# A change to a kernel

A Trainium2 kernel in Tile for eight cores. Each change is traced through the code before it is run; then its result is given, and at the end why.

## The inputs

From the reference program:

~~~python
kernel_name = 'mk_sandwich_d1_jaxref_r8_e8132b'
~~~

The reference program's inputs, by name, type and shape, before any split over the cores:

~~~text
L0_attn_hidden_states: bfloat16 [2, 512, 512]
L0_attn_in_proj_w: bfloat16 [18560, 512]
L0_attn_conv_w: bfloat16 [10240, 1, 4]
L0_attn_conv_b: bfloat16 [10240]
L0_attn_dt_bias: bfloat16 [128]
L0_attn_A_log: bfloat16 [128]
L0_attn_D: bfloat16 [128]
L0_attn_norm_w: bfloat16 [8192]
L0_attn_out_proj_w: bfloat16 [512, 8192]
L0_ffn_base_W: bfloat16 [512, 512]
L0_ffn_gate_W: bfloat16 [28, 512]
L0_ffn_lora_A: bfloat16 [28, 8, 512]
L0_ffn_lora_B: bfloat16 [28, 512, 8]
~~~

## The kernel

This version passes the check below. Parts that the changes do not touch are left out, as marked.

~~~python
import concourse.bass as bass
import concourse.tile as tile
from concourse import mybir
ALL = ("core_a", "core_b", "hbm")
BF = mybir.dt.bfloat16
F32 = mybir.dt.float32
U32 = mybir.dt.uint32
AF = mybir.ActivationFunctionType
OP = mybir.AluOpType
GROUPS = [list(range(8))]
def input_shard_spec():
    return {
        "L0_attn_dt_bias": (ALL,),
        "L0_attn_A_log": (ALL,),
        "L0_attn_D": (ALL,),
        "L0_attn_norm_w": (ALL,),
        "L0_attn_out_proj_w": (None, ALL),
    }
def kernel(tc: tile.TileContext, ins: dict, outs: list) -> None:
    nc = tc.nc
    out = outs[0]
    x_in = ins["L0_attn_hidden_states"]
    W = ins["L0_attn_in_proj_w"]
    conv_w = ins["L0_attn_conv_w"]
    conv_b = ins["L0_attn_conv_b"]
    V, S, G, T, Y = nc.vector, nc.scalar, nc.gpsimd, nc.tensor, nc.sync
    EPS = 1e-5
    PE_CONV = {(0, 6), (0, 7), (0, 8), (0, 9), (1, 7), (1, 8), (1, 9)}
    ET = mybir.EngineType
    RS512 = 512.0 ** -0.5
    with (
        tc.sbuf_pool(name="const", bufs=1) as cp,
        tc.sbuf_pool(name="work", bufs=2) as wp,
# ... lines 34 to 38 left out
    ):
        pid = Y.partition_id()
        xt = [cp.tile([128, 4, 512], BF, name=f"xt{b}") for b in range(2)]
        def load_x(b, t0, n):
            S.dma_start(
                out=xt[b][:, t0 : t0 + n, :],
                in_=x_in[b, 128 * t0 : 128 * (t0 + n), :].rearrange("(t p) f -> p t f", p=128),
            )
        alog_bf = cp.tile([128, 16], BF, name="alog_bf")
        dtb_bf = cp.tile([128, 16], BF, name="dtb_bf")
        load_x(0, 0, 2)
        load_x(0, 2, 2)
        load_x(1, 0, 2)
        load_x(1, 2, 2)
        WTdt = cp.tile([128, 4, 16], BF, name="WTdt")
        WTbc = cp.tile([128, 4, 256], BF, name="WTbc")
        WTx = cp.tile([128, 4, 1024], BF, name="WTx")
        WTg = cp.tile([128, 4, 1024], BF, name="WTg")
        def load_wg(q):
            Y.dma_start_transpose(
                out=WTg[:, :, 256 * q : 256 * q + 256],
                in_=W[bass.ds(pid * 1024 + 256 * q, 256), :],
            )
        load_wg(0)
        load_wg(1)
        load_wg(2)
        load_wg(3)
        Y.dma_start(out=alog_bf[:], in_=ins["L0_attn_A_log"][:].partition_broadcast(128))
        Y.dma_start(out=dtb_bf[:], in_=ins["L0_attn_dt_bias"][:].partition_broadcast(128))
        Y.dma_start_transpose(out=WTbc[:, :, 0:128], in_=W[bass.ds(pid * 128 + 16384, 128), :])
        Y.dma_start_transpose(out=WTbc[:, :, 128:256], in_=W[bass.ds(pid * 128 + 17408, 128), :])
        Y.dma_start_transpose(out=WTdt[:], in_=W[bass.ds(pid * 16 + 18432, 16), :])
        cw_bf = cp.tile([128, 10, 4], BF, name="cw_bf")
        cb_bf = cp.tile([128, 10], BF, name="cb_bf")
        Y.dma_start(out=cw_bf[:, 8, :], in_=conv_w[bass.ds(pid * 128 + 8192, 128), 0, :])
        Y.dma_start(out=cw_bf[:, 9, :], in_=conv_w[bass.ds(pid * 128 + 9216, 128), 0, :])
        Y.dma_start(
            out=cw_bf[:, 0:8, :],
            in_=conv_w[bass.ds(pid * 1024, 1024), 0, :].rearrange("(c p) k -> p c k", p=128),
        )
        with nc.allow_non_contiguous_dma(reason="small per-channel vectors"):
            Y.dma_start(out=cb_bf[:, 8:9], in_=conv_b[bass.ds(pid * 128 + 8192, 128)].unsqueeze(1))
            Y.dma_start(out=cb_bf[:, 9:10], in_=conv_b[bass.ds(pid * 128 + 9216, 128)].unsqueeze(1))
            Y.dma_start(
                out=cb_bf[:, 0:8],
                in_=conv_b[bass.ds(pid * 1024, 1024)].rearrange("(c p) -> p c", p=128),
            )
        for q in range(4):
            Y.dma_start_transpose(
                out=WTx[:, :, 256 * q : 256 * q + 256],
                in_=W[bass.ds(pid * 1024 + (8192 + 256 * q), 256), :],
            )
        ones = cp.tile([128, 128], BF, name="ones")
        ident = cp.tile([128, 128], BF, name="ident")
        Um = cp.tile([128, 128], BF, name="Um")
        SL = cp.tile([128, 128], BF, name="SL")
        V.memset(ones[:], 1.0)
        mhalf = cp.tile([128, 4], F32, name="mhalf")
        V.memset(mhalf[:], -0.5)
        one_c = cp.tile([128, 1], F32, name="one_c")
        V.memset(one_c[:], 1.0)
        G.affine_select(out=ident[:], in_=ones[:], pattern=[[1, 128]], base=0, channel_multiplier=-1,
                        compare_op=OP.is_equal, fill=0.0)
        def rpow(dst, ms_ap, eps):
            p, n = dst.shape[0], dst.shape[1]
            tmp = wp.tile([128, 4], F32, name="rs_tmp", tag="rs_tmp")
            G.tensor_scalar(out=tmp[:p, 0:n], in0=ms_ap, scalar1=eps, scalar2=None, op0=OP.add)
            G.tensor_tensor(out=dst, in0=tmp[:p, 0:n], in1=mhalf[:p, 0:n], op=OP.pow)
        xT = [cp.tile([128, 4, 512], BF, name=f"xT{b}") for b in range(2)]
        ln_mv, ln_rs = {}, {}
        def ln_stats(b, ts):
            mv = cp.tile([128, len(ts), 2], F32, name=f"ln_mv{b}{ts[0]}")
            rs = cp.tile([128, len(ts)], F32, name=f"ln_rs{b}{ts[0]}")
            for u, t in enumerate(ts):
                st = wp.tile([128, 6], F32, name="ln_st", tag="ln_st")
                V.bn_stats(out=st[:], in_=xt[b][:, t, :])
                V.bn_aggr(out=mv[:, u, :], in_=st[:])
                ln_mv[b, t], ln_rs[b, t] = mv[:, u, :], rs[:, u : u + 1]
            rpow(rs[:], mv[:, :, 1], EPS)
        xh_t = {}
        def ln_norm(b, t):
            xh = wp.tile([128, 512], BF, name="xh", tag="xh")
            V.tensor_scalar(out=xh[:], in0=xt[b][:, t, :], scalar1=ln_mv[b, t][:, 0:1], scalar2=ln_rs[b, t],
                            op0=OP.subtract, op1=OP.mult)
            xh_t[b, t] = xh
        def ln_T(b, t, dve_evac=False):
            xh = xh_t[b, t]
            ps = psA.tile([128, 4, 128], BF, name="ps_xT", tag="A")
            for k in range(4):
                T.transpose(ps[:, k, :], xh[:, 128 * k : 128 * k + 128], ident[:])
            if dve_evac:
                V.tensor_copy(out=xT[b][:, :, 128 * t : 128 * t + 128], in_=ps[:])
            else:
                S.activation(xT[b][:, :, 128 * t : 128 * t + 128], ps[:], AF.Copy)
        cw = cp.tile([128, 10, 4], F32, name="cw")
        cb = cp.tile([128, 10], F32, name="cb")
        dtb = cp.tile([128, 16], F32, name="dtb")
        negA = cp.tile([128, 16], F32, name="negA")
        D_f = cp.tile([128, 8], F32, name="D_f")
        nw = cp.tile([128, 8], F32, name="nw")
        D_bf = cp.tile([128, 8], BF, name="D_bf")
        nw_bf = cp.tile([128, 8], BF, name="nw_bf")
        diag = {}
        for ct in range(6, 10):
            diag[ct] = cp.tile([128, 4, 128], BF, name=f"diag{ct}")
        def make_diag(ct):
            G.affine_select(out=diag[ct][:], in_=cw[:, ct, :].unsqueeze(2).to_broadcast([128, 4, 128]),
                            pattern=[[0, 4], [1, 128]], base=0, channel_multiplier=-1, compare_op=OP.is_equal, fill=0.0)
        z = w1.tile([128, 8, 16], F32, name="dt_z")
        nz = w1.tile([128, 8, 16], F32, name="dt_nz")
        dtl = w1.tile([128, 8, 16], F32, name="dt_l")
        dt = cp.tile([128, 8, 16], F32, name="dt")
        dtA = cp.tile([128, 8, 16], BF, name="dtA")
        ea = cp.tile([128, 3, 8, 16], F32, name="ea")
        wd = cp.tile([128, 8, 16], F32, name="wd")
        nUm = cp.tile([128, 128], BF, name="nUm")
        lsp = cp.tile([128, 2, 128], BF, name="lsp")
        sp = cp.tile([128, 3, 2, 128], BF, name="sp")
        rsd = w1.tile([128, 2, 128], F32, name="rsd")
        eaT = cp.tile([128, 128], BF, name="eaT")
# ... lines 159 to 161 left out
        FLOOR, BIG = -16.0, -29952.0
        dtAc = cp.tile([128, 128], BF, name="dtAc")
        Ll = cp.tile([128, 2, 8, 128], BF, name="Ll")
        Lr = cp.tile([128, 8, 4, 128], BF, name="Lr")
        hsel = cp.tile([128, 2], BF, name="hsel")
        rsel = cp.tile([128, 1], F32, name="rsel")
        def l_sel():
            idr = ident[:].rearrange("p (g r) -> p g r", r=32)
            with nc.allow_low_precision("sums of one 1 and zeros"):
                V.tensor_reduce(out=hsel[:], in_=idr[:, :, 4:10].rearrange("p g (c a) -> p c g a", c=2), op=OP.add,
                                axis=mybir.AxisListType.XY)
                V.tensor_reduce(out=rsel[:], in_=idr[:, :, 0:3], op=OP.add, axis=mybir.AxisListType.XY)
        def l_init():
            for g in range(4):
                r = slice(32 * g, 32 * g + 32)
                G.affine_select(out=Ll[r, 0, 0, :], in_=ones[r, :], pattern=[[1, 128]], base=54,
                                channel_multiplier=-6, compare_op=OP.is_ge, fill=0.0)
                G.affine_select(out=Ll[r, 0, 0, :], in_=Ll[r, 0, 0, :], pattern=[[-1, 128]], base=-49,
                                channel_multiplier=6, compare_op=OP.is_ge, fill=0.0)
                G.affine_select(out=Lr[r, 0, 0:2, :], in_=hsel[r, :].unsqueeze(2).to_broadcast([32, 2, 128]),
                                pattern=[[0, 2], [1, 128]], base=54, channel_multiplier=-6, compare_op=OP.is_ge,
                                fill=BIG)
        def l_rep1():
            V.tensor_scalar(out=Ll[:, 1, 0, :], in0=Ll[:, 0, 0, :], scalar1=rsel[:], scalar2=None, op0=OP.add)
            V.tensor_copy(out=Ll[:, 0, :, :], in_=Ll[:, 1, 0:1, :].to_broadcast([128, 8, 128]))
            V.tensor_copy(out=Ll[:, 1, 1:8, :], in_=Ll[:, 0, 1:8, :])
        def l_rep2():
            V.tensor_copy(out=Lr[:, 0, 2:4, :], in_=Lr[:, 0, 0:2, :])
            V.tensor_copy(out=Lr[:, 1:8, :, :], in_=Lr[:, 0:1, :, :].to_broadcast([128, 7, 4, 128]))
        def l_splits():
            V.tensor_copy(out=sp[:, 0, :, :], in_=psq_t[0][:, 0:2, :])
            V.tensor_tensor(out=rsd[:], in0=psq_t[0][:, 0:2, :], in1=sp[:, 0, :, :], op=OP.subtract)
            G.tensor_copy(out=sp[:, 1, :, :], in_=rsd[:])
            G.tensor_tensor(out=sp[:, 2, :, :], in0=rsd[:], in1=sp[:, 1, :, :], op=OP.subtract)
        def l_out():
            Y.dma_start(out=d_e.rearrange("t (h i) -> (t h) i", i=128), in_=eaT[:])
            Y.dma_start(out=d_c.rearrange("k p i -> p k i"), in_=sp[:, :, 0, :])
            for k in range(3):
                Y.dma_start(out=d_q[:, k, :, :].rearrange("h t j -> t h j"), in_=sp[:, k, 1, :])
        def l_in():
            for g in range(4):
                Y.dma_start(
                    out=Lr[32 * g : 32 * g + 3, 1:8, :, :].rearrange("k t h i -> k t (h i)"),
                    in_=d_c.rearrange("k (t g h) i -> g k t (h i)", g=4, h=4)[g, :, 1:8, :],
                )
                for u in range(2):
                    Y.dma_start(out=Ll[32 * g + 4 : 32 * g + 10, u, :, :].rearrange("r t j -> r (t j)"),
                                in_=d_q[4 * g + 2 * u : 4 * g + 2 * u + 2, :, :, :].rearrange("h k t j -> (h k) (t j)"))
        psq_t = {}
        def dt_mm():
            ps = psA.tile([128, 8, 16], F32, name="ps_dt", tag="A")
            for b in range(2):
                for t in range(4):
                    for k in range(4):
                        T.matmul(ps[:, 4 * b + t, :], lhsT=xT[b][:, k, 128 * t : 128 * t + 128], rhs=WTdt[:, k, :],
                                 start=(k == 0), stop=(k == 3))
            V.tensor_tensor(out=z[:], in0=ps[:], in1=dtb[:].unsqueeze(1).to_broadcast([128, 8, 16]), op=OP.add)
            V.scalar_tensor_tensor(out=nz[:], in0=z[:], scalar=-1.0, in1=z[:], op0=OP.mult, op1=OP.min)
        def dt_softplus():
            S.activation(nz[:], nz[:], AF.Exp)
            S.activation(dtl[:], nz[:], AF.Ln, bias=one_c[:])
        def dt_decay():
            V.scalar_tensor_tensor(out=dt[:], in0=z[:], scalar=0.0, in1=dtl[:], op0=OP.max, op1=OP.add)
            V.tensor_tensor(out=dtA[:], in0=dt[:], in1=negA[:].unsqueeze(1).to_broadcast([128, 8, 16]), op=OP.mult)
            V.tensor_scalar(out=nz[:], in0=dt[:], scalar1=1e-30, scalar2=None, op0=OP.max)
            S.activation(dtl[:], nz[:], AF.Ln)
            dl = dtl[:].rearrange("p a b -> p (a b)")
            G.tensor_copy(out=lsp[:, 0, :], in_=dl)
            G.tensor_tensor(out=lsp[:, 1, :], in0=dl, in1=lsp[:, 0, :], op=OP.subtract)
            V.tensor_scalar(out=dtAc[:], in0=dtA[:].rearrange("p a b -> p (a b)"), scalar1=FLOOR, scalar2=None,
                            op0=OP.max)
        def dt_cs():
            ps2 = psA.tile([128, 3, 128], F32, name="ps_cs", tag="A")
            for i, m in enumerate((Um, ones, SL)):
                T.matmul(ps2[:, i, :], lhsT=m[:], rhs=dtA[:].rearrange("p a b -> p (a b)"), start=True, stop=True)
            S.activation(ea[:].rearrange("p a b c -> p a (b c)"), ps2[:], AF.Exp)
            V.tensor_tensor(out=wd[:], in0=ea[:, 2, :, :], in1=dt[:], op=OP.mult)
            psq = psA.tile([128, 3, 128], F32, name="ps_q", tag="A")
            T.matmul(psq[:, 2, :], lhsT=dtA[:].rearrange("p a b -> p (a b)"), rhs=Um[:], start=True, stop=True)
            T.matmul(psq[:, 0, :], lhsT=dtAc[:], rhs=Um[:], start=True, stop=True)
            T.matmul(psq[:, 1, :], lhsT=dtAc[:], rhs=nUm[:], start=True, stop=False)
            T.matmul(psq[:, 1, :], lhsT=lsp[:, 0, :], rhs=ident[:], start=False, stop=False)
            T.matmul(psq[:, 1, :], lhsT=lsp[:, 1, :], rhs=ident[:], start=False, stop=True)
            S.activation(eaT[:], psq[:, 2, :], AF.Exp)
            psq_t[0] = psq
        xcm = [cp.tile([128, 10, 512], BF, name=f"xcm{b}") for b in range(2)]
        xtok = [cp.tile([128, 4, 1024], BF, name=f"xtok{b}") for b in range(2)]
        btok = [cp.tile([128, 4, 128], BF, name=f"btok{b}") for b in range(2)]
        NX = 4
        xraw = [cp.tile([128, 4 + 512], BF, name=f"xraw{i}") for i in range(NX)]
# ... lines 252 to 255 left out
        def flush(n=0):
            while len(pend) > n:
                pend.pop(0)()
        def x_done(b, ct):
            if ct < 8:
                Y.dma_start_transpose(out=xtok[b][:, :, 128 * ct : 128 * ct + 128], in_=xcm[b][:, ct, :])
            elif ct == 8:
                Y.dma_start_transpose(out=btok[b][:], in_=xcm[b][:, 8, :])
        last_taps = []
        def last_tap():
            if last_taps:
                last_taps.pop()()
        def proj_ct(b, ct, dve_first=False, dve_evac=False):
            ps = psA.tile([128, 512], F32, name="ps_x", tag="A")
            for k in range(4):
                w = WTx[:, k, 128 * ct : 128 * ct + 128] if ct < 8 else WTbc[:, k, 128 * (ct - 8) : 128 * (ct - 7)]
                T.matmul(ps[:], lhsT=w, rhs=xT[b][:, k, :], start=(k == 0), stop=(k == 3))
            if (b, ct) in PE_CONV:
                xr = xraw[cnt[0] % NX]
                cnt[0] += 1
                if dve_evac:
                    V.tensor_copy(out=xr[:, 4:], in_=ps[:])
                else:
                    S.activation(xr[:, 4:], ps[:], AF.Copy)
                def second():
                    ps2 = psA.tile([128, 512], F32, name="ps_c", tag="A")
                    for k in range(4):
                        T.matmul(ps2[:], lhsT=diag[ct][:, k, :], rhs=xr[:, 1 + k : 513 + k], start=(k == 0),
                                 stop=(k == 3))
                    S.activation(xcm[b][:, ct, :], ps2[:], AF.Silu, bias=cb[:, ct : ct + 1])
                    x_done(b, ct)
            else:
                acc = w4.tile([128, 512], F32, name="cacc", tag="cacc")
                if dve_first:
                    V.tensor_scalar(out=acc[:], in0=ps[:], scalar1=cw[:, ct, 3:4], scalar2=cb[:, ct : ct + 1],
                                    op0=OP.mult, op1=OP.add)
                else:
                    S.activation(acc[:], ps[:], AF.Identity, bias=cb[:, ct : ct + 1], scale=cw[:, ct, 3:4])
                def tap(k):
                    s = 3 - k
                    V.scalar_tensor_tensor(out=acc[:, s:], in0=ps[:, : 512 - s], scalar=cw[:, ct, k : k + 1],
                                           in1=acc[:, s:], op0=OP.mult, op1=OP.add)
                tap(2)
                last_tap()
                tap(1)
                last_taps.append(lambda: tap(0))
                mine = last_taps[0]
                def second():
                    if last_taps and last_taps[0] is mine:
                        last_tap()
                    S.activation(xcm[b][:, ct, :], acc[:], AF.Silu)
                    x_done(b, ct)
            pend.append(second)
        gt = [cp.tile([128, 4, 1024], BF, name=f"gt{b}") for b in range(2)]
        def proj_gate(b, t, h):
            ps = psA.tile([128, 512], F32, name="ps_g", tag="A")
            for k in range(4):
                T.matmul(ps[:], lhsT=xT[b][:, k, 128 * t : 128 * t + 128], rhs=WTg[:, k, 512 * h : 512 * h + 512],
                         start=(k == 0), stop=(k == 3))
            S.activation(gt[b][:, t, 512 * h : 512 * h + 512], ps[:], AF.Silu)
        diagD = cp.tile([128, 8, 128], BF, name="diagD")
        WoT = cp.tile([128, 8, 512], BF, name="WoT")
# ... lines 318 to 320 left out
        def make_R(i):
            b, t = bt(i)
            Rt[i] = wp.tile([128, 16, 128], BF, name="R", tag="M")
            G.affine_select(out=Rt[i][:], in_=dtA[:, i, :].unsqueeze(2).to_broadcast([128, 16, 128]),
                            pattern=[[0, 16], [1, 128]], base=0, channel_multiplier=-1, compare_op=OP.is_ge, fill=0.0)
        def xv(i):
            b, t = bt(i)
            return xtok[b][:, t, :].rearrange("p (h d) -> p h d", d=64)
        def make_xd(i, eng):
            xdt[i] = w3.tile([128, 16, 64], BF, name="xd", tag="xd")
            eng.tensor_tensor(out=xdt[i][:], in0=xv(i), in1=wd[:, i, :].unsqueeze(2).to_broadcast([128, 16, 64]),
                              op=OP.mult)
        def make_xs(i, eng):
            eng.tensor_tensor(out=xv(i), in0=xv(i), in1=dt[:, i, :].unsqueeze(2).to_broadcast([128, 16, 64]),
                              op=OP.mult)
        def make_dec(i):
            b, t = bt(i)
            if t in (1, 2):
                dect[i] = w1.tile([128, 1024], BF, name="dec", tag="dec")
                for h in range(2):
                    hs = slice(512 * h, 512 * h + 512)
                    G.tensor_tensor(out=dect[i][:, hs].rearrange("p (h d) -> p h d", d=64),
                                    in0=state[i - 1][:, hs].rearrange("p (h d) -> p h d", d=64),
                                    in1=ea[:, 1, i, 8 * h : 8 * h + 8].unsqueeze(2).to_broadcast([128, 8, 64]),
                                    op=OP.mult)
        def do_GT(i):
            b, t = bt(i)
            tok = slice(128 * t, 128 * t + 128)
            ps = psA.tile([128, 128], F32, name="ps_G", tag="A")
            T.matmul(ps[:], lhsT=xcm[b][:, 8, tok], rhs=xcm[b][:, 9, tok], start=True, stop=True)
            GTmt[i] = wp.tile([128, 128], BF, name="GTm", tag="GTm")
            V.tensor_tensor(out=GTmt[i][:], in0=ps[:], in1=Um[:], op=OP.mult)
            Mt[i] = wp.tile([128, 16, 128], BF, name="M", tag="M")
        def do_L0(i, q):
            ps = psA.tile([128, 4, 128], F32, name="ps_L", tag="A")
            T.matmul(ps[:], lhsT=SL[:], rhs=Rt[i][:, 4 * q : 4 * q + 4, :], start=True, stop=True)
            Lt[i, q] = ps
        def do_L(i):
            for g in range(4):
                Lt[i, g] = psA.tile([128, 4, 128], F32, name="ps_L", tag="A")
            for u in range(2):
                for g in range(4):
                    r = slice(32 * g, 32 * g + 32)
                    T.matmul(Lt[i, g][:, 2 * u : 2 * u + 2, :], lhsT=Ll[r, u, i, :], rhs=Lr[r, i, 2 * u : 2 * u + 2, :],
                             start=True, stop=True, tile_position=(32 * g, 0))
        Ls = {}
        def do_E(i, q):
            if i < 2:
                if q == 0:
                    both = wp.tile([128, 16, 128], BF, name="L0", tag="CE")
                    Ls[i, 0], Ls[i, 1] = both[:, 0:8, :], both[:, 8:16, :]
            elif q % 2 == 0:
                Ls[i, q // 2] = wp.tile([128, 8, 128], BF, name="L", tag="L")[:]
            d = 4 * (q % 2)
            S.activation(Ls[i, q // 2][:, d : d + 4, :], Lt[i, q][:], AF.Exp)
        def do_M(i, j):
            src = Ls[i, j]
            V.tensor_tensor(out=Mt[i][:, 8 * j : 8 * j + 8, :], in0=src,
                            in1=GTmt[i][:].unsqueeze(1).to_broadcast([128, 8, 128]), op=OP.mult)
        eaB, CEt = {}, {}
        def load_eaB(i):
            k = len(eaB) % 2
            eaB[i] = WTg[:, :, 512 * k : 512 * k + 512]
            Y.dma_start(out=eaB[i], in_=d_e[i, :].rearrange("(q c) -> q c", q=4).partition_broadcast(128))
        def do_CE(i, lo, hi, eng):
# ... lines 386 to 388 left out
            if i not in CEt:
                CEt[i] = wp.tile([128, 16, 128], BF, name="CE", tag="CE")
# ... lines 391 to 396 left out
        def do_s(i, h):
            b, t = bt(i)
            if t == 3:
                return
            ps = psA.tile([128, 512], F32, name="ps_s", tag="A")
            T.matmul(ps[:], lhsT=btok[b][:, t, :], rhs=xdt[i][:, 8 * h : 8 * h + 8, :], start=True, stop=True)
            pss_t[i, h] = ps
        def do_Sn(i, h):
# ... lines 405 to 407 left out
            if h == 0:
                state[i] = wp.tile([128, 1024], BF, name="Sn", tag="Sn")
# ... lines 410 to 415 left out
        def do_y(i, h):
            b, t = bt(i)
            tok = slice(128 * t, 128 * t + 128)
            ps = psA.tile([128, 512], F32, name="ps_y", tag="A")
# ... lines 420 to 433 left out
        def do_v(i, h):
            b, t = bt(i)
            if h == 0:
                vt[i] = wp.tile([128, 1024], BF, name="v", tag="v")
            V.tensor_tensor(out=vt[i][:, 512 * h : 512 * h + 512], in0=psy_t[i, h][:],
                            in1=gt[b][:, t, 512 * h : 512 * h + 512], op=OP.mult)
        pst_t = {}
        def do_T(i):
            if i < 4:
                vTt[i] = wp.tile([128, 8, 128], BF, name="vT", tag="vT")
                Y.dma_start_transpose(out=vTt[i][:], in_=vt[i][:])
                return
            ps = psA.tile([128, 8, 128], BF, name="ps_t", tag="A")
            for c in range(8):
                T.transpose(ps[:, c, :], vt[i][:, 128 * c : 128 * c + 128], ident[:])
            pst_t[i] = ps
            vTt[i] = wp.tile([128, 8, 128], BF, name="vT", tag="vT")
        def do_evac(i):
            if i < 4:
                return
            S.activation(vTt[i][:], pst_t[i][:], AF.Copy)
        def do_T_half(i, h):
            if h == 0:
                vTt[i] = wp.tile([128, 8, 128], BF, name="vT", tag="vT")
            ps = psA.tile([128, 4, 128], BF, name="ps_t", tag="A")
            for c in range(4):
                T.transpose(ps[:, c, :], vt[i][:, 512 * h + 128 * c : 512 * h + 128 * c + 128], ident[:])
            if h == 0:
                S.activation(vTt[i][:, 0:4, :], ps[:], AF.Copy)
            else:
                V.tensor_copy(out=vTt[i][:, 4:8, :], in_=ps[:])
        ss_t = {}
        def do_sq(i):
            ss_t[i] = wp.tile([128, 1], F32, name="ss", tag="ss")
            sq = w1.tile([128, 1024], BF, name="sq", tag="sq")
            S.activation(sq[:], vt[i][:], AF.Square, scale=1.0 / 32.0, accum_out=ss_t[i][:])
        def do_rr(i):
            rrt[i] = wp.tile([128, 1], F32, name="rr", tag="rr")
            rpow(rrt[i][:], ss_t[i][:], EPS)
        def do_out(i, half):
            if half == 0:
                zt[i] = psA.tile([128, 512], F32, name="ps_z", tag="A")
            for c in range(4 * half, 4 * half + 4):
                T.matmul(zt[i][:], lhsT=vTt[i][:, c, :], rhs=WoT[:, c, :], start=(c == 0), stop=(c == 7))
        def do_part(i):
            b, t = bt(i)
            S.activation(part[b][:, t, :], zt[i][:], AF.Copy, scale=rrt[i][:])
        baseT = cp.tile([128, 4, 512], BF, name="baseT")
        GAT = cp.tile([128, 4, 256], BF, name="GAT")
        gw = cp.tile([28, 512], BF, name="gw")
        lb = cp.tile([128, 4, 224], BF, name="lb")
        lbT = cp.tile([112, 2, 512], BF, name="lbT")
        xown = cp.tile([128, 512], BF, name="xown")
        xoc = cp.tile([128, 512], BF, name="xoc")
        iota_u = cp.tile([128, 28], mybir.dt.int32, name="iota_u")
        iota_f = cp.tile([128, 28], F32, name="iota_f")
        def ffn_loads():
            Y.dma_start_transpose(out=GAT[:, :, 0:224], in_=ins["L0_ffn_lora_A"][:, :, :].rearrange("e r d -> (e r) d"))
            Y.dma_start(out=gw[:], in_=ins["L0_ffn_gate_W"][:, :])
            lbv = ins["L0_ffn_lora_B"][:, :, :].rearrange("e (c p) r -> p c e r", p=128)
            for c in range(4):
                Y.dma_start(out=lb[:, c, :].rearrange("p (e r) -> p e r", r=8), in_=lbv[:, c, :, :])
            for i in range(8):
                b, t = bt(i)
                Y.dma_start(out=xown[16 * i : 16 * i + 16, :], in_=x_in[b, bass.ds(pid * 16 + 128 * t, 16), :])
        wsum = cp.tile([128, 16], F32, name="wsum")
        bsum = cp.tile([128, 4], F32, name="bsum")
        def scale_wo(ct):
            if ct % 2:
                V.tensor_scalar(out=WoT[:, ct, :], in0=WoT[:, ct, :], scalar1=nw[:, ct : ct + 1], scalar2=None,
                                op0=OP.mult, op1=OP.add, accum_out=wsum[:, ct : ct + 1])
                return
            S.activation(WoT[:, ct, :], WoT[:, ct, :], AF.Copy, scale=nw[:, ct : ct + 1],
                         accum_out=wsum[:, ct : ct + 1])
        def center_wo(cts):
            if 0 in cts:
                V.tensor_scalar(out=wsum[:, 8:16], in0=wsum[:, 0:8], scalar1=1.0 / 512.0, scalar2=None, op0=OP.mult)
            for ct in cts:
                V.tensor_scalar(out=WoT[:, ct, :], in0=WoT[:, ct, :], scalar1=wsum[:, 8 + ct : 9 + ct],
                                scalar2=None, op0=OP.subtract)
        lbs = {}
        def ffn_prep_g():
            ps = psA.tile([128, 4, 32], BF, name="ps_gw", tag="A")
            for k in range(4):
                T.transpose(ps[:, k, 0:28], gw[:, 128 * k : 128 * k + 128], ident[:28, :28])
            S.activation(GAT[:, :, 224:252], ps[:, :, 0:28], AF.Copy)
        def ffn_prep_t():
            for j in range(2):
                ps = psA.tile([128, 4, 128], BF, name="ps_lb", tag="A")
                for c in range(4):
                    T.transpose(ps[:112, c, :], lb[:, c, 112 * j : 112 * j + 112], ident[:])
                sm = wp.tile([112, 1], F32, name="lbs", tag="lbs")
                S.activation(lbT[:, j, :], ps[:112].rearrange("p c o -> p (c o)"), AF.Copy, accum_out=sm[:])
                lbs[j] = sm
        def ffn_prep_c():
            for j in range(2):
                sm = lbs[j]
                V.tensor_scalar(out=sm[:], in0=sm[:], scalar1=1.0 / 512.0, scalar2=None, op0=OP.mult)
                V.tensor_scalar(out=lbT[:, j, :], in0=lbT[:, j, :], scalar1=sm[:], scalar2=None, op0=OP.subtract)
        btree = {}
        def ffn_prep_b():
            n, src = 256, baseT
            tree = wp.tile([128, 4, 256], F32, name="tree", tag="M")
            while n >= 16:
                G.tensor_tensor(out=tree[:, :, 0:n], in0=src[:, :, 0:n], in1=src[:, :, n : 2 * n], op=OP.add)
                n, src = n // 2, tree
            btree[0] = tree
        def ffn_prep_b2():
            V.tensor_reduce(out=bsum[:], in_=btree[0][:, :, 0:16], op=OP.add, axis=mybir.AxisListType.X)
            V.tensor_scalar(out=bsum[:], in0=bsum[:], scalar1=1.0 / 512.0, scalar2=None, op0=OP.mult)
            G.tensor_tensor(out=baseT[:], in0=baseT[:], in1=bsum[:].unsqueeze(2).to_broadcast([128, 4, 512]),
                            op=OP.subtract)
        def xown_prep():
            st = wp.tile([128, 6], F32, name="xo_st", tag="xo_st")
            mv = wp.tile([128, 2], F32, name="xo_mv", tag="xo_mv")
            V.bn_stats(out=st[:], in_=xown[:])
            V.bn_aggr(out=mv[:], in_=st[:])
            V.tensor_scalar(out=xoc[:], in0=xown[:], scalar1=mv[:, 0:1], scalar2=None, op0=OP.subtract)
        sel = cp.tile([128, 208], BF, name="sel")
# ... lines 553 to 557 left out
        def open_sends():
            S.activation(rx0[:, 0, 0:1], vTt[3][:, 0, 0:1], AF.Copy)
            cm = tc.collective(replica_groups=GROUPS, shared_outs=dsts, sems=5)
            opened.append((cm, cm.__enter__()))
        def send(j):
            cc = opened[0][1]
            src = part[0][:] if j == 0 else part[1][:, j - 1, :]
            pat = "R (S q) t f -> S (R q) t f" if j == 0 else "R (S q) f -> S (R q) f"
            incs[j] = cc.remote_dma_broadcast_einops(dsts[j], src, remote_sem=cc.sems[j], rearrange=pat)
        def recv(j):
            cm, cc = opened[0]
            cc.wait_inc(cc.sems[j], incs[j], acquire=[dsts[j]])
            if j == 4:
                cm.__exit__(None, None, None)
        def do_red(i):
            g, m, first, last = (0, 96, 0, 5) if i < 6 else (1, 128, 6, 7)
            if i == first:
                red[g] = psA.tile([m, 512], F32, name="ps_red", tag="A")
            T.matmul(red[g][:], lhsT=sel[:, 112 - 16 * i : 112 - 16 * i + m], rhs=rx[i], start=(i == first),
                     stop=(i == last))
        fin = cp.tile([128, 512], BF, name="fin")
# ... lines 579 to 582 left out
        def open_gather():
            cm = tc.collective(replica_groups=GROUPS, shared_outs=gdst, sems=3)
            gopen.append((cm, cm.__enter__()))
        def gather(k):
            cc = gopen[0][1]
            b, t0, m = gath[k]
            r = 64 * b + 16 * t0
            gincs[k] = cc.remote_dma_broadcast_einops(gdst[k], fin[r : r + 16 * m, :], remote_sem=cc.sems[k],
                                                      repeat="R (t q) f -> S (R q) t f", sizes={"q": 16})
        def gathered(k):
            cm, cc = gopen[0]
            cc.wait_inc(cc.sems[k], gincs[k], acquire=[gdst[k]])
            if k == 2:
                cm.__exit__(None, None, None)
        def store(k):
            b, t0, m = gath[k]
            Y.dma_start(out=out[b, 128 * t0 : 128 * (t0 + m), :].rearrange("(t p) f -> p t f", p=128), in_=gdst[k])
        tw = {k: cp.tile([128, 1], F32, name=f"t_{k}") for k in
              ("ms1", "rs1", "ms2", "rs2", "e3", "b3", "ms3", "s3", "df", "ex", "p0")}
        x2T = cp.tile([128, 4, 128], BF, name="x2T")
        m8, i8, if8 = cp.tile([128, 8], F32, name="m8"), cp.tile([128, 8], U32, name="i8"), cp.tile([128, 8], F32,
                                                                                                   name="if8")
        q01 = cp.tile([128, 2, 28], F32, name="q01")
        hg = cp.tile([128, 224], BF, name="hg")
        hT = cp.tile([112, 2, 128], BF, name="hT")
        x1c = w1.tile([128, 512], BF, name="x1c", tag="x1c")
        x1f = w1.tile([128, 512], F32, name="x1f", tag="x1f")
        b1 = cp.tile([128, 1], F32, name="b1")
        phalf = cp.tile([128, 1], F32, name="phalf")
        class Tail:
            def __init__(self, g, lo, hi):
                self.g, self.n, self.R = g, hi, slice(lo, hi)
                self.w = {k: t[lo:hi, :] for k, t in tw.items()}
            def sqacc(self, src, dst, bias):
                j = w1.tile([128, 1024], BF, name="sq", tag="sq")
                S.activation(j[self.R, 0:512], src, AF.Square, scale=RS512, bias=bias[self.R, :], accum_out=dst)
            def s1(self):
                w, R = self.w, self.R
                self.sqacc(red[self.g][R, :], w["ms1"], b1)
                G.tensor_tensor(out=w["rs1"], in0=w["ms1"], in1=mhalf[R, 0:1], op=OP.pow)
            def s2a(self):
                R = self.R
                V.scalar_tensor_tensor(out=x1c[R, :], in0=red[self.g][R, :], scalar=self.w["rs1"], in1=xoc[R, :],
                                       op0=OP.mult, op1=OP.add)
            def s2q(self):
                self.sqacc(x1c[self.R, :], self.w["ms2"], b1)
            def s2(self):
                n, R = self.n, self.R
                ps = psA.tile([128, 4, n], BF, name="ps_x2", tag="A")
                for k in range(4):
                    T.transpose(ps[:, k, :], x1c[:n, 128 * k : 128 * k + 128], ident[:n, :n])
                V.tensor_copy(out=x2T[:, :, R], in_=ps[:, :, R])
            def s2r(self):
                w, R = self.w, self.R
                G.tensor_tensor(out=w["rs2"], in0=w["ms2"], in1=mhalf[R, 0:1], op=OP.pow)
            def s2b(self):
                w, R = self.w, self.R
                G.tensor_scalar(out=w["e3"], in0=w["ms2"], scalar1=EPS / 512.0, scalar2=None, op0=OP.mult)
                G.tensor_tensor(out=w["b3"], in0=w["e3"], in1=phalf[R, :], op=OP.pow)
            def s3(self):
                n = self.n
                self.psg = psA.tile([n, 32], F32, name="ps_lg", tag="A")
                self.psr = psA.tile([n, 256], F32, name="ps_r", tag="A")
                for ps, lo, hi in ((self.psg, 224, 252), (self.psr, 0, 224)):
                    for k in range(4):
                        T.matmul(ps[:, 0 : hi - lo], lhsT=x2T[:, k, :n], rhs=GAT[:, k, lo:hi], start=(k == 0),
                                 stop=(k == 3))
            def s3b(self, ks=range(4)):
                if 0 in ks:
                    self.psb = psA.tile([self.n, 512], F32, name="ps_b", tag="A")
                for k in ks:
                    T.matmul(self.psb[:], lhsT=x2T[:, k, : self.n], rhs=baseT[:, k, :], start=(k == 0), stop=False)
# ... lines 655 to 675 left out
            def s5(self):
                n, R = self.n, self.R
                psh = psA.tile([112, 2, n], BF, name="ps_h", tag="A")
                for j in range(2):
                    T.transpose(psh[:, j, :], hg[:n, 112 * j : 112 * j + 112], ident[:n, :n])
                V.tensor_copy(out=hT[:, :, R], in_=psh[:, :, R])
            def s6a(self):
                R = self.R
                V.scalar_tensor_tensor(out=x1f[R, :], in0=red[self.g][R, :], scalar=self.w["rs1"], in1=xown[R, :],
                                       op0=OP.mult, op1=OP.add)
            def s6(self):
                for j in range(2):
                    T.matmul(self.psb[:], lhsT=hT[:, j, : self.n], rhs=lbT[:, j, :], start=False, stop=(j == 1))
            def s6q(self):
                w, R = self.w, self.R
                self.sqacc(self.psb[R, :], w["ms3"], tw["b3"])
            def s6r(self):
                w, R = self.w, self.R
                G.tensor_tensor(out=w["s3"], in0=w["ms3"], in1=mhalf[R, 0:1], op=OP.pow)
            def s7(self):
                R = self.R
                V.scalar_tensor_tensor(out=fin[R, :], in0=self.psb[R, :], scalar=self.w["s3"], in1=x1f[R, :],
                                       op0=OP.mult, op1=OP.add)
        eA = cp.tile([128, 16], F32, name="eA")
        warm = cp.tile([128, 512], BF, name="warm")
        V.memset(warm[:], 0.0)
        def keep_warm(n):
            ps = psA.tile([128, 512], F32, name="ps_w", tag="A")
            for _ in range(n):
                T.matmul(ps[:], lhsT=warm[:, 0:128], rhs=warm[:], start=True, stop=True)
        keep_warm(11)
        S.activation(eA[:, 0:1], one_c[:], AF.Silu)
        ln_stats(0, (0,))
        ln_stats(0, (1,))
        ln_norm(0, 0)
        ln_T(0, 0)
        ln_stats(0, (2, 3))
        ln_norm(0, 1)
        ln_T(0, 1)
        proj_gate(0, 0, 0)
        ln_stats(1, (0,))
        ln_norm(0, 2)
        ln_norm(0, 3)
        ln_T(0, 2)
        ln_T(0, 3)
        G.affine_select(out=Um[:], in_=ones[:], pattern=[[1, 128]], base=0, channel_multiplier=-1,
                        compare_op=OP.is_ge, fill=0.0)
        G.affine_select(out=SL[:], in_=ones[:], pattern=[[-1, 128]], base=0, channel_multiplier=1,
                        compare_op=OP.is_gt, fill=0.0)
        V.tensor_scalar(out=nUm[:], in0=Um[:], scalar1=-1.0, scalar2=None, op0=OP.mult)
        G.iota(iota_u[:], pattern=[[1, 28]], base=0, channel_multiplier=0)
        proj_gate(0, 0, 1)
        ln_stats(1, (1,))
        proj_gate(0, 1, 0)
        ln_norm(1, 0)
        ln_stats(1, (2,))
        ln_norm(1, 1)
        ln_stats(1, (3,))
        ln_T(1, 0)
        proj_gate(0, 1, 1)
        l_sel()
        l_init()
        ln_T(1, 1)
        for t in (2, 3):
            ln_norm(1, t)
            ln_T(1, t)
        V.tensor_copy(out=iota_f[:], in_=iota_u[:])
        V.memset(sel[:], 0.0)
        V.memset(b1[:], (EPS / 512.0) ** 0.5)
        V.memset(phalf[:], 0.5)
        with nc.allow_low_precision("sums of one 1 and seven 0"):
            V.tensor_reduce(out=sel[:, 112:128], in_=ident[:].rearrange("p (r q) -> p q r", q=16), op=OP.add,
                            axis=mybir.AxisListType.X)
        V.tensor_copy(out=dtb[:], in_=dtb_bf[:])
        V.tensor_copy(out=cw[:], in_=cw_bf[:])
        make_diag(8)
        make_diag(9)
        with nc.allow_non_contiguous_dma(reason="small per-channel vectors"):
            dv = ins["L0_attn_D"][:].rearrange("(c two) -> two c", two=2)
            G.dma_start(out=D_bf[0:64, :], in_=dv[0, :].partition_broadcast(64))
            G.dma_start(out=D_bf[64:128, :], in_=dv[1, :].partition_broadcast(64))
            G.dma_start(out=nw_bf[:], in_=ins["L0_attn_norm_w"][:].rearrange("(c p) -> p c", p=128))
        dt_mm()
        V.tensor_copy(out=cb[:], in_=cb_bf[:])
        S.activation(eA[:], alog_bf[:], AF.Exp)
        dt_softplus()
        V.tensor_scalar(out=negA[:], in0=eA[:], scalar1=-1.0, scalar2=None, op0=OP.mult)
        proj_ct(0, 8, dve_evac=True)
        proj_ct(0, 9, dve_evac=True)
        dt_decay()
        make_R(0)
        make_R(1)
        proj_ct(0, 0, dve_first=True)
        dt_cs()
        l_rep1()
        l_rep2()
        l_splits()
        proj_ct(0, 1, dve_first=True)
        proj_ct(0, 2, dve_first=True)
        for q in range(4):
            do_L0(0, q)
            do_E(0, q)
        for q in range(4):
            do_L0(1, q)
            do_E(1, q)
        flush(2)
        G.tensor_copy(out=nw[:], in_=nw_bf[:])
        G.tensor_copy(out=D_f[:], in_=D_bf[:])
        make_diag(7)
        make_diag(6)
        gates = [(b, t, h) for h in range(2) for b in range(2) for t in range(4) if b or t > 1]
        seq = ("g X03 P07 X04 g P06 X05 g P18 X10 P19 X11 g P17 X12 g X13 X14 g X15 g X16 g g g g g").split()
        for item in seq:
            if item == "g":
                proj_gate(*gates.pop(0))
                if len(gates) == 5:
                    load_eaB(1)
                continue
            b, ct = int(item[1]), int(item[2])
            proj_ct(b, ct, dve_evac=False)
            flush(3)
            if item == "X03":
                Y.dma_start_transpose(out=baseT[:], in_=ins["L0_ffn_base_W"][:, :])
                Y.dma_start_transpose(out=WoT[:], in_=ins["L0_attn_out_proj_w"][:, :])
            if item == "X05":
                do_GT(0)
                do_M(0, 0)
# ... lines 803 to 812 left out
            if item == "X15":
                center_wo(range(8))
            if item == "X03":
                for c in range(8):
                    G.affine_select(out=diagD[:, c, :], in_=D_f[:, c : c + 1].to_broadcast([128, 128]),
                                    pattern=[[1, 128]], base=0, channel_multiplier=-1, compare_op=OP.is_equal,
                                    fill=0.0)
            if item == "X11":
                l_out()
                l_in()
                ffn_loads()
            if item == "X04":
                ffn_prep_b()
            if item == "P17":
# ... lines 827 to 833 left out
        POOL = {2: [4], 3: [5, 6]}
        OUT = {0: [], 1: [], 2: [0], 3: [1], 4: [2, 3], 5: [4], 6: [5]}
        NEXT = {1: 3, 2: 5, 3: 6, 5: 7}
# ... lines 837 to 969 left out
~~~

## The check

Each version is built for the chip and then run in the instruction-level simulator with its race detector on. The run must end, and the outputs must be finite and agree with the reference within bounds. A version can fail by a data race, a semaphore race, a deadlock, NaN or inf, wrong values, a read of memory that it has not written, or a refusal by the build. The simulator fills memory that was never written with NaN and refuses most reads of bytes that still belong to an earlier tile. Tile gives a tile its slot at its first write; tiles of one tag take their slots in the order in which the code first writes them, while other ready work may be reordered; a deadlock over slots is found when the kernel is built.

## Change 1, to the kernel above

~~~diff
--- before.py
+++ after.py
@@ -39,8 +39,8 @@
     ):
         pid = Y.partition_id()
         xt = [cp.tile([128, 4, 512], BF, name=f"xt{b}") for b in range(2)]
-        def load_x(b, t0, n):
-            S.dma_start(
+        def load_x(b, t0, n, eng=S):
+            eng.dma_start(
                 out=xt[b][:, t0 : t0 + n, :],
                 in_=x_in[b, 128 * t0 : 128 * (t0 + n), :].rearrange("(t p) f -> p t f", p=128),
             )
@@ -49,7 +49,6 @@
         load_x(0, 0, 2)
         load_x(0, 2, 2)
         load_x(1, 0, 2)
-        load_x(1, 2, 2)
         WTdt = cp.tile([128, 4, 16], BF, name="WTdt")
         WTbc = cp.tile([128, 4, 256], BF, name="WTbc")
         WTx = cp.tile([128, 4, 1024], BF, name="WTx")
@@ -61,33 +60,46 @@
             )
         load_wg(0)
         load_wg(1)
+        load_x(1, 2, 2, Y)
         load_wg(2)
         load_wg(3)
+        Y.dma_start_transpose(out=WTdt[:], in_=W[bass.ds(pid * 16 + 18432, 16), :])
         Y.dma_start(out=alog_bf[:], in_=ins["L0_attn_A_log"][:].partition_broadcast(128))
         Y.dma_start(out=dtb_bf[:], in_=ins["L0_attn_dt_bias"][:].partition_broadcast(128))
         Y.dma_start_transpose(out=WTbc[:, :, 0:128], in_=W[bass.ds(pid * 128 + 16384, 128), :])
         Y.dma_start_transpose(out=WTbc[:, :, 128:256], in_=W[bass.ds(pid * 128 + 17408, 128), :])
-        Y.dma_start_transpose(out=WTdt[:], in_=W[bass.ds(pid * 16 + 18432, 16), :])
+        def load_wx(q):
+            Y.dma_start_transpose(
+                out=WTx[:, :, 256 * q : 256 * q + 256],
+                in_=W[bass.ds(pid * 1024 + (8192 + 256 * q), 256), :],
+            )
+        load_wx(0)
         cw_bf = cp.tile([128, 10, 4], BF, name="cw_bf")
         cb_bf = cp.tile([128, 10], BF, name="cb_bf")
-        Y.dma_start(out=cw_bf[:, 8, :], in_=conv_w[bass.ds(pid * 128 + 8192, 128), 0, :])
-        Y.dma_start(out=cw_bf[:, 9, :], in_=conv_w[bass.ds(pid * 128 + 9216, 128), 0, :])
         Y.dma_start(
             out=cw_bf[:, 0:8, :],
             in_=conv_w[bass.ds(pid * 1024, 1024), 0, :].rearrange("(c p) k -> p c k", p=128),
         )
         with nc.allow_non_contiguous_dma(reason="small per-channel vectors"):
-            Y.dma_start(out=cb_bf[:, 8:9], in_=conv_b[bass.ds(pid * 128 + 8192, 128)].unsqueeze(1))
-            Y.dma_start(out=cb_bf[:, 9:10], in_=conv_b[bass.ds(pid * 128 + 9216, 128)].unsqueeze(1))
             Y.dma_start(
                 out=cb_bf[:, 0:8],
                 in_=conv_b[bass.ds(pid * 1024, 1024)].rearrange("(c p) -> p c", p=128),
             )
-        for q in range(4):
-            Y.dma_start_transpose(
-                out=WTx[:, :, 256 * q : 256 * q + 256],
-                in_=W[bass.ds(pid * 1024 + (8192 + 256 * q), 256), :],
-            )
+        load_wx(1)
+        Y.dma_start(out=cw_bf[:, 8, :], in_=conv_w[bass.ds(pid * 128 + 8192, 128), 0, :])
+        Y.dma_start(out=cw_bf[:, 9, :], in_=conv_w[bass.ds(pid * 128 + 9216, 128), 0, :])
+        with nc.allow_non_contiguous_dma(reason="small per-channel vectors"):
+            Y.dma_start(out=cb_bf[:, 8:9], in_=conv_b[bass.ds(pid * 128 + 8192, 128)].unsqueeze(1))
+            Y.dma_start(out=cb_bf[:, 9:10], in_=conv_b[bass.ds(pid * 128 + 9216, 128)].unsqueeze(1))
+        load_wx(2)
+        load_wx(3)
+        D_bf = cp.tile([128, 8], BF, name="D_bf")
+        nw_bf = cp.tile([128, 8], BF, name="nw_bf")
+        with nc.allow_non_contiguous_dma(reason="small per-channel vectors"):
+            dv = ins["L0_attn_D"][:].rearrange("(c two) -> two c", two=2)
+            Y.dma_start(out=D_bf[0:64, :], in_=dv[0, :].partition_broadcast(64))
+            Y.dma_start(out=D_bf[64:128, :], in_=dv[1, :].partition_broadcast(64))
+            Y.dma_start(out=nw_bf[:], in_=ins["L0_attn_norm_w"][:].rearrange("(c p) -> p c", p=128))
         ones = cp.tile([128, 128], BF, name="ones")
         ident = cp.tile([128, 128], BF, name="ident")
         Um = cp.tile([128, 128], BF, name="Um")
@@ -136,8 +148,6 @@
         negA = cp.tile([128, 16], F32, name="negA")
         D_f = cp.tile([128, 8], F32, name="D_f")
         nw = cp.tile([128, 8], F32, name="nw")
-        D_bf = cp.tile([128, 8], BF, name="D_bf")
-        nw_bf = cp.tile([128, 8], BF, name="nw_bf")
         diag = {}
         for ct in range(6, 10):
             diag[ct] = cp.tile([128, 4, 128], BF, name=f"diag{ct}")
@@ -182,12 +192,12 @@
                                 pattern=[[0, 2], [1, 128]], base=54, channel_multiplier=-6, compare_op=OP.is_ge,
                                 fill=BIG)
         def l_rep1():
-            V.tensor_scalar(out=Ll[:, 1, 0, :], in0=Ll[:, 0, 0, :], scalar1=rsel[:], scalar2=None, op0=OP.add)
-            V.tensor_copy(out=Ll[:, 0, :, :], in_=Ll[:, 1, 0:1, :].to_broadcast([128, 8, 128]))
-            V.tensor_copy(out=Ll[:, 1, 1:8, :], in_=Ll[:, 0, 1:8, :])
+            G.tensor_scalar(out=Ll[:, 1, 0, :], in0=Ll[:, 0, 0, :], scalar1=rsel[:], scalar2=None, op0=OP.add)
+            G.tensor_copy(out=Ll[:, 0, :, :], in_=Ll[:, 1, 0:1, :].to_broadcast([128, 8, 128]))
+            G.tensor_copy(out=Ll[:, 1, 1:8, :], in_=Ll[:, 0, 1:8, :])
         def l_rep2():
-            V.tensor_copy(out=Lr[:, 0, 2:4, :], in_=Lr[:, 0, 0:2, :])
-            V.tensor_copy(out=Lr[:, 1:8, :, :], in_=Lr[:, 0:1, :, :].to_broadcast([128, 7, 4, 128]))
+            G.tensor_copy(out=Lr[:, 0, 2:4, :], in_=Lr[:, 0, 0:2, :])
+            G.tensor_copy(out=Lr[:, 1:8, :, :], in_=Lr[:, 0:1, :, :].to_broadcast([128, 7, 4, 128]))
         def l_splits():
             V.tensor_copy(out=sp[:, 0, :, :], in_=psq_t[0][:, 0:2, :])
             V.tensor_tensor(out=rsd[:], in0=psq_t[0][:, 0:2, :], in1=sp[:, 0, :, :], op=OP.subtract)
@@ -240,10 +250,12 @@
             T.matmul(psq[:, 2, :], lhsT=dtA[:].rearrange("p a b -> p (a b)"), rhs=Um[:], start=True, stop=True)
             T.matmul(psq[:, 0, :], lhsT=dtAc[:], rhs=Um[:], start=True, stop=True)
             T.matmul(psq[:, 1, :], lhsT=dtAc[:], rhs=nUm[:], start=True, stop=False)
+            S.activation(eaT[:], psq[:, 2, :], AF.Exp)
+            psq_t[0] = psq
+        def dt_lnd():
+            psq = psq_t[0]
             T.matmul(psq[:, 1, :], lhsT=lsp[:, 0, :], rhs=ident[:], start=False, stop=False)
             T.matmul(psq[:, 1, :], lhsT=lsp[:, 1, :], rhs=ident[:], start=False, stop=True)
-            S.activation(eaT[:], psq[:, 2, :], AF.Exp)
-            psq_t[0] = psq
         xcm = [cp.tile([128, 10, 512], BF, name=f"xcm{b}") for b in range(2)]
         xtok = [cp.tile([128, 4, 1024], BF, name=f"xtok{b}") for b in range(2)]
         btok = [cp.tile([128, 4, 128], BF, name=f"btok{b}") for b in range(2)]
@@ -709,36 +721,64 @@
         ln_stats(0, (1,))
         ln_norm(0, 0)
         ln_T(0, 0)
-        ln_stats(0, (2, 3))
+        ln_stats(0, (2,))
         ln_norm(0, 1)
         ln_T(0, 1)
+        ln_stats(0, (3,))
         proj_gate(0, 0, 0)
+        ln_norm(0, 2)
+        ln_T(0, 2)
         ln_stats(1, (0,))
-        ln_norm(0, 2)
         ln_norm(0, 3)
-        ln_T(0, 2)
+        proj_gate(0, 1, 0)
         ln_T(0, 3)
+        ln_stats(1, (1,))
+        ln_norm(1, 0)
         G.affine_select(out=Um[:], in_=ones[:], pattern=[[1, 128]], base=0, channel_multiplier=-1,
                         compare_op=OP.is_ge, fill=0.0)
+        proj_gate(0, 2, 0)
+        ln_T(1, 0)
+        ln_stats(1, (2,))
+        ln_norm(1, 1)
+        proj_gate(0, 3, 0)
+        ln_T(1, 1)
+        ln_stats(1, (3,))
+        ln_norm(1, 2)
+        proj_gate(1, 0, 0)
+        ln_T(1, 2)
+        ln_norm(1, 3)
+        ln_T(1, 3)
         G.affine_select(out=SL[:], in_=ones[:], pattern=[[-1, 128]], base=0, channel_multiplier=1,
                         compare_op=OP.is_gt, fill=0.0)
+        G.iota(iota_u[:], pattern=[[1, 28]], base=0, channel_multiplier=0)
+        V.tensor_copy(out=dtb[:], in_=dtb_bf[:])
+        dt_mm()
+        S.activation(eA[:], alog_bf[:], AF.Exp)
+        dt_softplus()
         V.tensor_scalar(out=nUm[:], in0=Um[:], scalar1=-1.0, scalar2=None, op0=OP.mult)
-        G.iota(iota_u[:], pattern=[[1, 28]], base=0, channel_multiplier=0)
-        proj_gate(0, 0, 1)
-        ln_stats(1, (1,))
-        proj_gate(0, 1, 0)
-        ln_norm(1, 0)
-        ln_stats(1, (2,))
-        ln_norm(1, 1)
-        ln_stats(1, (3,))
-        ln_T(1, 0)
-        proj_gate(0, 1, 1)
+        V.tensor_scalar(out=negA[:], in0=eA[:], scalar1=-1.0, scalar2=None, op0=OP.mult)
+        proj_ct(0, 8, dve_evac=True)
+        proj_ct(0, 9, dve_evac=True)
+        V.tensor_copy(out=cw[:], in_=cw_bf[:])
+        V.tensor_copy(out=cb[:], in_=cb_bf[:])
+        dt_decay()
+        make_R(0)
+        make_R(1)
+        proj_ct(0, 0, dve_first=True)
+        proj_ct(0, 1, dve_first=True)
+        dt_cs()
+        proj_ct(0, 2, dve_first=True)
+        dt_lnd()
+        l_splits()
+        for q in range(4):
+            do_L0(0, q)
+            do_E(0, q)
+        make_diag(8)
+        make_diag(9)
+        for q in range(4):
+            do_L0(1, q)
+            do_E(1, q)
         l_sel()
-        l_init()
-        ln_T(1, 1)
-        for t in (2, 3):
-            ln_norm(1, t)
-            ln_T(1, t)
         V.tensor_copy(out=iota_f[:], in_=iota_u[:])
         V.memset(sel[:], 0.0)
         V.memset(b1[:], (EPS / 512.0) ** 0.5)
@@ -746,49 +786,17 @@
         with nc.allow_low_precision("sums of one 1 and seven 0"):
             V.tensor_reduce(out=sel[:, 112:128], in_=ident[:].rearrange("p (r q) -> p q r", q=16), op=OP.add,
                             axis=mybir.AxisListType.X)
-        V.tensor_copy(out=dtb[:], in_=dtb_bf[:])
-        V.tensor_copy(out=cw[:], in_=cw_bf[:])
-        make_diag(8)
-        make_diag(9)
-        with nc.allow_non_contiguous_dma(reason="small per-channel vectors"):
-            dv = ins["L0_attn_D"][:].rearrange("(c two) -> two c", two=2)
-            G.dma_start(out=D_bf[0:64, :], in_=dv[0, :].partition_broadcast(64))
-            G.dma_start(out=D_bf[64:128, :], in_=dv[1, :].partition_broadcast(64))
-            G.dma_start(out=nw_bf[:], in_=ins["L0_attn_norm_w"][:].rearrange("(c p) -> p c", p=128))
-        dt_mm()
-        V.tensor_copy(out=cb[:], in_=cb_bf[:])
-        S.activation(eA[:], alog_bf[:], AF.Exp)
-        dt_softplus()
-        V.tensor_scalar(out=negA[:], in0=eA[:], scalar1=-1.0, scalar2=None, op0=OP.mult)
-        proj_ct(0, 8, dve_evac=True)
-        proj_ct(0, 9, dve_evac=True)
-        dt_decay()
-        make_R(0)
-        make_R(1)
-        proj_ct(0, 0, dve_first=True)
-        dt_cs()
-        l_rep1()
-        l_rep2()
-        l_splits()
-        proj_ct(0, 1, dve_first=True)
-        proj_ct(0, 2, dve_first=True)
-        for q in range(4):
-            do_L0(0, q)
-            do_E(0, q)
-        for q in range(4):
-            do_L0(1, q)
-            do_E(1, q)
         flush(2)
         G.tensor_copy(out=nw[:], in_=nw_bf[:])
         G.tensor_copy(out=D_f[:], in_=D_bf[:])
         make_diag(7)
         make_diag(6)
-        gates = [(b, t, h) for h in range(2) for b in range(2) for t in range(4) if b or t > 1]
-        seq = ("g X03 P07 X04 g P06 X05 g P18 X10 P19 X11 g P17 X12 g X13 X14 g X15 g X16 g g g g g").split()
+        gates = [(b, t, h) for h in range(2) for b in range(2) for t in range(4) if h or (b and t)]
+        seq = ("g X03 P07 X04 g P06 X05 g P18 X10 P19 X11 g P17 X12 g X13 X14 g X15 g X16 g g g g").split()
         for item in seq:
             if item == "g":
                 proj_gate(*gates.pop(0))
-                if len(gates) == 5:
+                if len(gates) == 8:
                     load_eaB(1)
                 continue
             b, ct = int(item[1]), int(item[2])
@@ -823,6 +831,9 @@
                 ffn_loads()
             if item == "X04":
                 ffn_prep_b()
+                l_init()
+                l_rep1()
+                l_rep2()
             if item == "P17":
                 for i in range(3):
                     make_xd(i, G)
~~~

### Trace

1. The hunks, in order.
 - `load_x` gains `eng=S`; the fourth load, `xt[1][:, 2:4, :]`, moves to the Y queue between `load_wg(1)` and `load_wg(2)`.
 - The `WTdt` transpose moves ahead of `alog_bf`; `load_wx(q)` replaces the `WTx` loop. The loads of `cw_bf` and `cb_bf` are reordered, and `D_bf`/`nw_bf` are allocated and loaded earlier, on Y instead of G.
 - `l_rep1`, `l_rep2` move from V to G (`Ll`, `Lr`).
 - `dt_cs` is split: two matmuls into `psq[:, 1, :]` become `dt_lnd` (psA tag "A").
 - The prologue is reordered: five `proj_gate` calls with h=0, then dt, the first projections, and L0/E.
 - The gates list becomes `if h or (b and t)`, `seq` loses one `g`, and the trigger for `load_eaB(1)` changes from `len(gates) == 5` to `== 8`.
 - `l_init`, `l_rep1`, `l_rep2` move into the X04 step.

2. Loads. Does the new order leave a piece unloaded? `WTx` is filled by q = 0, 1, 2, 3 at columns 0, 256, 512, 768, four of 256 = 1024. `cw_bf` gets 0:8, 8, 9; `cb_bf` gets 0:8, 8:9, 9:10. All present. All DMA transposes shown stay on one queue, Y, so no second transposing stream appears. The `D_bf`, `nw_bf` loads cast nothing: tile BF, and G, which allows casts, is replaced by Y. Their inputs have to be bf16 for that; `alog_bf` and `dtb_bf`, siblings from the same input dict, are already loaded into BF tiles on Y. Nothing printed shows a different dtype for these two.

3. G instead of V in `l_rep1`/`l_rep2`. Operands are SBUF tiles `Ll`, `Lr`, `rsel`, never PSUM, so the GpSimd ban on PSUM is not met. Each op reads and writes the same partitions 0-127. The Trainium skill warns that consecutive Pool instructions do not bar one core from another, and asks a wait only where a different core wrote the partitions; here core k reads what core k wrote, and Tile emits waits on tracked overlaps anyway.

4. `l_sel` runs before the loop and writes `hsel`, `rsel`; `l_init` reads `hsel` and `l_rep1` reads `rsel` at X04. `l_in`, which overwrites rows of `Ll` and `Lr`, is at X11, later in `seq`. So the initial fill does not overwrite the DMA rows. Closed by the order X04 ... X11.

5. The `psq` split. Does a later start clear the group's bits? In the bank the order is start on [2], start on [0], start on [1], then `dt_lnd` twice with `start=False` on [1]. `psq` is [128,3,128] F32 = 1536 bytes, inside one 2 KiB bank; `proj_ct(0, 2)` between uses its own tile, and no printed start falls in the `psq` bank afterwards. By the skill's PSUM rules the bits of [1] remain set, so the last two add. `eaT` reads [2] before `dt_lnd`, and Tile serializes same-bank engines. `l_splits` follows `dt_lnd`. The values agree with the former ones.

6. PSUM slots: `psA` depth is in the left-out lines. At `proj_ct(0, 2)` the live tiles are `psq`, the `ps_x` of ct 1 (its `tap(0)` is issued by `last_tap()` inside this call) and the new one. Three live tiles; the old code already holds four `ps_L` tiles at once in `do_L`. No cycle appears.

7. New order of readers. `dtb` is copied before `dt_mm`; `negA` before `dt_decay`; `cw`, `cb` before `proj_ct(0, 0, dve_first=True)`. `proj_ct(0, 8)` and `(0, 9)` are in `PE_CONV` and read no `cw` until `second()`, which first runs in `flush(2)`, after `make_diag(8)` and `make_diag(9)`. `Um`, `SL`, `nUm` precede `dt_cs`. `xT` for all eight tiles is complete before `dt_mm`; the early gates (0,0), (0,1), (0,2), (0,3), (1,0) each need an `ln_T`. `proj_gate(0, 3, 0)` follows `ln_T(0, 3)`, `proj_gate(1, 0, 0)` follows `ln_T(1, 0)`. Fine.

8. Gates by count. New list: h=0 gives (1,1), (1,2), (1,3); h=1 gives eight; total 11. `seq` has `g` at the start, after X04, X05, X11, X12, X14, X15, then four after X16: 11. With five in the prologue this makes 16, each (b,t,h) once.

9. `load_eaB(1)`. It writes `WTg[:, :, 0:512]` when `len(eaB)` is 0. Are the h=0 gates done? Length 8 comes after the third pop, (1,3,0): yes, all h=0 reads are issued, so overwriting that half is sound. The other side of the DMA is its source, `in_=d_e[i, :]`.
 Who writes `d_e`? `Y.dma_start(out=d_e.rearrange(...), in_=eaT[:])` in `l_out`, called under `if item == "X11"`.
 By hand: pop 1 at the first `g`, length 10; X03, P07, X04; pop 2, length 9; P06, X05; pop 3, length 8, `load_eaB(1)` is traced here. Only then P18, X10, P19, X11, and `l_out`.
 In the old code the length was 5 after the seventh pop, the `g` after X15, with X11 behind it. So the old order was write then read; the new order is read then write.

10. Could a dependency repair this? Tile takes dependencies from the order of tracing: a read traced before the write gets no RAW edge to it; the later write must instead wait for the read. Both DMAs are on Y and issued in that order. The printed code has no earlier writer of `d_e`; its declaration and lines 803 to 812 are left out, and no unseen write is assumed. `eaT` being computed early does not help, since `d_e` is a separate DRAM buffer.

11. Effect: row 1 of `d_e` has never been written when the DMA reads it. It would carry the NaN fill into `WTg`, and on through `eaB[1]`, which `do_CE` (partly left out) presumably consumes; but the read of unwritten memory comes before any such arithmetic.

12. Weighing. Steps 2 to 8 close. Step 9 is certain on every schedule, as the trace order puts the read first. It is expected to be met as a read of unwritten DRAM; NaN further on is the second possible face of the same fault.

Verdict before the run: it reads memory that it has not written, or goes out of bounds (chance of passing: 4 in 100).

### Result

The version produced NaN or inf.

~~~text
concourse.bass_interp.WorkerFailure: Worker process crashed during simulation: 1 (exit code 1), 2 (exit code 1), 3 (exit code 1), 4 (exit code 1), 5 (exit code 1), 6 (exit code 1), 7 (exit code 1), 8 (exit code 1)
Worker 1 raised bass_rust.NonfiniteError: d_e_192 has 262144 nan elements, 100%
(The other workers' errors are in this exception's `raised`, and on stderr.)
~~~

## Trying a fix

Step 9 found it: `d_e_192` is `d_e`, and 262144 = 128 × 2048 elements is the broadcast row that `load_eaB(1)` reads, all NaN. The repair must trace the load after `l_out`; the gate following X11 leaves length 7, the earliest such count.

~~~diff
--- before.py
+++ after.py
@@ -797,5 +797,5 @@
             if item == "g":
                 proj_gate(*gates.pop(0))
-                if len(gates) == 8:
+                if len(gates) == 7:
                     load_eaB(1)
                 continue
~~~

Length 7 occurs once, at the pop after X11, so the load follows `l_out` and waits for its write. The three h=0 gates of the list are popped by then, so `WTg[:, :, 0:512]` is free, and the old trigger came later still, after X15. The remaining risk is a fault that the NaN hid, likeliest in the Pool sequence `l_init`, `l_rep1`, `l_rep2`. This risk looks small. Chance of passing: 88 in 100.

The patched version passed the check.

The run confirms the patch, and no second fault shows; the patched version was not run on a chip. It cures the order: `load_eaB(1)` now waits for the store of `d_e`. The whole change stays; only a start of this load ahead of X11 is given up. The pass does not prove the Pool sequence `l_init`, `l_rep1`, `l_rep2`. Calling `load_eaB(1)` after `l_out()` in the X11 branch would mend it too.

## Why change 1 failed

The rule comes from the code and the language: dependencies follow the order written, so a read of `d_e` written before its store gets no wait on it. Before the change the list had 12 entries, and `len(gates) == 5` fell after the seventh `g`, behind X15 and so behind `l_out`.

On a chip (not run) harm is likely: the load would fetch whatever bytes DRAM held into `eaB[1]`. Its use in `do_CE` is left out.

The trace in hindsight. Step 9 decided it: the third pop, then X11. The verdict named the wrong kind of failure, since the checker reported the unwritten read itself as NaN in `d_e_192`, where step 12 looked for NaN only further on.

Step 3 is false in "here core k reads what core k wrote". Q7 cores count from the operand's start, so `l_init`'s 32-partition slices are all written by cores 0 and 1, while `l_rep1` reads partitions 32 to 127 with cores 2 to 7. The patched version has these lines too; the waits that Tile emits on tracked overlaps stand between.

The pass of the patched version settles, for the check, steps 2, 5, 6 and 8: dtypes, the `psq` group, PSUM slots, gate order. Steps 6 and 10 touched left-out lines; step 11's consumer is a guess.

To carry over. When a list or sequence that drives a trigger such as `len(gates) == 8` is changed, work out at which item the trigger now fires and check that every buffer it reads, here `d_e`, is written earlier in the code.
